# A change to a kernel

A Trainium2 kernel in raw Bass. Each change is traced through the code before it is run; then its result is given, and at the end why.

## The inputs

The reference program's inputs, by name, type and shape:

~~~text
x: float32 [64, 128, 128]
adj: float32 [64, 128, 128]
L0_gnn_w_se: float32 [3, 128]
L0_gnn_b_se: float32 [3]
L0_gnn_conv1_w: float32 [128, 128, 1]
L0_gnn_bn1_g: float32 [128]
L0_gnn_bn1_b: float32 [128]
L0_gnn_bn1_m: float32 [128]
L0_gnn_bn1_v: float32 [128]
L0_gnn_conv2_w: float32 [128, 128, 17]
L0_gnn_bn2_g: float32 [128]
L0_gnn_bn2_b: float32 [128]
L0_gnn_bn2_m: float32 [128]
L0_gnn_bn2_v: float32 [128]
L0_gnn_w_msg: float32 [128, 128]
L0_gnn_b_msg: float32 [128]
L0_gnn_w_ih: float32 [384, 256]
L0_gnn_b_ih: float32 [384]
L0_gnn_w_hh: float32 [384, 128]
L0_gnn_b_hh: float32 [384]
L1_gnn_weight: float32 [128, 128]
L1_gnn_bias: float32 [128]
~~~

## The kernel

This version passes the check below. Parts that the changes do not touch are left out, as marked.

~~~python
import concourse.bass as bass
from concourse import mybir
from contextlib import ExitStack
F32 = mybir.dt.float32
F32R = mybir.dt.float32r
ALU = mybir.AluOpType
ACT = mybir.ActivationFunctionType
AX = mybir.AxisListType
B, N, D = 64, 128, 128
GG = 4
W = GG * N
NG = B // GG
# ... lines 13 to 30 left out
def gnn_kernel(nc, x_in, adj_in, vec_in, early_in, conv_in, gate_in, late_in, bias_in, out):
    ctx = ExitStack()
    with ctx:
# ... lines 34 to 50 left out
        gate = x_ring[:].rearrange("p s w -> p (s w)")[:, 5 * W:5 * W + 9 * D]
        gate_hi = sb("gate_hi", [128, 9 * D], F32R)
        gate_lo = sb("gate_lo", [128, 9 * D], F32R)
        bias = sb("bias", [128, MS])
        late = sb("late", [128, 2 * D])
        w_l1, l1_bias = late[:, 0:D], late[:, D:2 * D].unsqueeze(1).to_broadcast([128, GG, D])
# ... lines 57 to 104 left out
        h2 = [piece(8), piece(9)]
# ... lines 106 to 110 left out
        pF, pH, pP, pQ = pb("pF"), pb("pH"), pb("pP"), pb("pQ")
        pNR = pb("pNR", 1024)
        pN, pR = pNR[:, 0:W], pNR[:, W:2 * W]
        pZ, pI = pb("pZ"), pb("pI")
# ... lines 115 to 118 left out
        vec_loaded, early_loaded, conv_loaded, gate_loaded, late_loaded, bias_loaded = map(
            sem, ("vec_loaded", "early_loaded", "conv_loaded", "gate_loaded", "late_loaded", "bias_loaded"))
# ... lines 121 to 124 left out
        early_rounded, early_split, gate_rounded, gate_split, ms_marked, bias_placed = map(
            sem, ("early_rounded", "early_split", "gate_rounded", "gate_split", "ms_marked", "bias_placed"))
        wsum_set, w_rounded, w_split, diff_set, t0_set = map(
            sem, ("wsum_set", "w_rounded", "w_split", "diff_set", "t0_set"))
# ... lines 129 to 131 left out
        conv1_done, c1_set, pre_set, cxhi_set, cxlo_set = map(
            sem, ("conv1_done", "c1_set", "pre_set", "cxhi_set", "cxlo_set"))
# ... lines 134 to 136 left out
        dist_done, exp_set, att_set, msg_set, nmp_done, nhi_set, nlo_set = map(
            sem, ("dist_done", "exp_set", "att_set", "msg_set", "nmp_done", "nhi_set", "nlo_set"))
# ... lines 139 to 143 left out
        ghn_set, tr_set, tz_set, rh_set, v_set, nn_set, zh_set, zn_set, oT_set = map(
            sem, ("ghn_set", "tr_set", "tz_set", "rh_set", "v_set", "nn_set", "zh_set", "zn_set", "oT_set"))
        o_placed, x1_set, st2_set, mv2_set, ve2_set, rs2_set, nb2_set, h2_set, x1b_set = map(
            sem, ("o_placed", "x1_set", "st2_set", "mv2_set", "ve2_set", "rs2_set", "nb2_set", "h2_set", "x1b_set"))
        uT_done, uT_set, l1_done, out_set = map(sem, ("uT_done", "uT_set", "l1_done", "out_set"))
        h2_half, uT_half_done, uT_half_set, l1_half, out_half = map(
            sem, ("h2_half", "uT_half_done", "uT_half_set", "l1_half", "out_half"))
        def have(eng, s, n):
            if n > 0:
                eng.wait_ge(s, n)
# ... lines 154 to 156 left out
        def adjs(g, j=None):
            t = adj_ring[:, g % ARING]
            return t if j is None else t[:, j * N:(j + 1) * N]
        def half(pair_of, g):
            return pair_of[(g // 2) % 2][:, (g % 2) * W:(g % 2 + 1) * W]
        def graph(t, j):
            return t[:, j * N:(j + 1) * N]
# ... lines 164 to 172 stand in the diff
            return (pQ, pP)[e][:].rearrange("p (s h w) -> p s h w", s=2, h=2)
        def turn_bank(g):
            return pI if g == 1 else pF
        def conv1_bank(g):
            return pQ if g == 1 else pH
        def rows_bank(g):
            return (pZ, pI)[g] if g < 2 else (pH if g % 2 else pF)
        def sums_bank(g):
            return (pZ, pI)[g] if g < 2 else pF
        def dist_bank(g):
            return rows_bank(g)
        def z_bank(g):
            return pQ if g % 2 else pZ
        def taps(n, first=0):
            return slice(first * D, (first + n) * D)
        W_PARTS = (taps(4, A0), taps(4, A2), taps(1, T16), taps(8, M21), None, taps(4, M22), taps(8, M12))
        W_SUMS = (0, 0, 0, 1, 0, 3, 2)
        def w_part(w, k):
            if k == 4:
                return w[:, taps(16, A0)].rearrange("p (a b w) -> p b a w", a=2, b=2)[:, 1]
# ... lines 193 to 199 stand in the diff
            return 4 + 5 * (t - 1) if t else 0
        def pre_before(t):
            return 5 * (t - 1) if t else 0
# ... lines 203 to 214 left out
        def _(sp):
            def load_x(g):
                sp.dma_start(xs(g), x_in[:, g * W:(g + 1) * W]).then_inc(x_loaded[g % XRING], 16)
            def load_adj(g):
                sp.dma_start(adjs(g), adj_in[:, g * W:(g + 1) * W]).then_inc(adj_loaded[g % ARING], 16)
# ... lines 220 to 228 left out
            sp.dma_start(gate, gate_in).then_inc(gate_loaded, 16)
# ... lines 230 to 235 left out
            sp.wait_ge(gate_split, 1)
            for g in range(5, XRING):
                load_x(g)
            for g in range(NG):
# ... lines 240 to 242 left out
                if g == END:
                    sp.wait_ge(out_half, 1)
                    sp.dma_start(two(out[:, g * W:(g + 1) * W], 0), two(xs(g), 0)).then_inc(stored[g % XRING], 16)
                    sp.wait_ge(out_set, NG)
                    sp.dma_start(two(out[:, g * W:(g + 1) * W], 1), two(xs(g), 1)).then_inc(stored[g % XRING], 16)
                    continue
                sp.wait_ge(out_set, g + 1)
# ... lines 250 to 253 left out
            for i in range(XRING):
                sp.wait_ge(stored[i], 16 * (len(range(i, NG, XRING)) + (i == END % XRING)))
        @block.tensor
        def _(pe):
# ... lines 258 to 280 left out
            def even_tap(j):
                return half_rate(pQ, 0, (A0, A2)[j % 2] + j // 2, j, start=j == 0)
            def sum_tap(j):
                return half_rate(pP, 1, (M21, M23)[j % 2] + j // 2, j, start=j == 0, stop=j == 6)
            def odd_tap(j):
                return half_rate(pP, 3, (A1, A3)[j % 2] + j // 2, j, start=j == 0)
            def four(first, more=False):
                return list(range(first, first + 4)) + ([T16] if more else [])
            def gate_part(acc, part, which, m_hi, m_lo, start, stop):
                w = slice((3 * part + which) * D, (3 * part + which + 1) * D)
                return split_product(acc, gate_hi[:, w], gate_lo[:, w], m_hi, m_lo, start, stop)
            def keep_clock(n):
                for _ in range(n):
                    pe.matmul(pP[:, 0:N], ident[:], ident[:], start=True, stop=True)
            def end_pass(e):
# ... lines 296 to 305 stand in the diff
                    pe.wait_ge(uT_half_set, 1)
                else:
                    have(pe, uT_set, END + 1)
                for j in (2 * e, 2 * e + 1):
                    last = pe.matmul(graph(end_out_bank[e], j), graph(h2[END % 2], j), w_l1, start=True, stop=True)
                last.then_inc(l1_done if e else l1_half, 1)
            def x_turn(g):
                have(pe, hn_set, g + 1)
                if g % 2 == 0:
                    have(pe, nlo_set, g if g > 2 else 0)
# ... lines 316 to 319 left out
                for j in range(GG):
                    last = pe.transpose(lane(turn_bank(g)[:], j), graph(hn[g % 2], j), ident[:])
                last.then_inc(hT_placed, 1)
            def conv1(g):
                if g == 0:
                    pe.wait_ge(early_split, 1)
                have(pe, hlo_set, g + 1)
                if g % 2 == 0:
                    have(pe, x1_set, g - 3)
                if g > 1:
                    have(pe, c1_set, g)
                split_product(conv1_bank(g)[:], early_hi[:], early_lo[:], half(h_hi, g), half(h_lo, g), True, True)\
                    .then_inc(conv1_done, 1)
            def messages(g):
                have(pe, hG_set, g + 1)
                pe.wait_ge(bias_placed, g + 1)
                for j in range(GG):
                    last = pe.matmul(ms[:, j, 0:MS], graph(hn[g % 2], j), w_ms, start=False, stop=True,
                                     skip_group_check=True)
                last.then_inc(ms_done, 1)
            def rows_turn(g):
                have(pe, pair_set, g + 1)
                if g % 2 == 0 and g > 1:
                    have(pe, hlo_set, g + 2)
                    have(pe, hG_set, g + 2)
                elif g > 1:
                    have(pe, c1_set, g + 1)
                pe.transpose(rows_bank(g)[:, 0:N], pair[:].rearrange("p s g x y v -> p (s g x y v)"), ident[:])\
                  .then_inc(turned, 1)
            def distances(g):
                have(pe, left_set, g + 1)
                have(pe, right_set, g + 1)
                pe.matmul(dist_bank(g)[:], left[:], right[:].rearrange("r g n -> r (g n)"),
                          start=True, stop=True).then_inc(dist_done, 1)
            def neighbour_sums(g):
                have(pe, att_set, g + 1)
                have(pe, msg_set, g + 1)
                if g % 2 and g > 1:
                    have(pe, nlo_set, g)
                for j in range(GG):
                    last = pe.matmul(lane(sums_bank(g)[:], j), graph(msg[g % 2], j), graph(att[g % 2], j), start=True, stop=True)
                last.then_inc(nmp_done, 1)
            def gates_h(g):
                if g == 0:
# ... lines 364 to 370 stand in the diff
                if g % 2:
                    have(pe, tr_set, g)
                gate_part(pR, 2, 0, half(h_hi, g), half(h_lo, g), True, False)
                if g == 0:
                    have(pe, nlo_set, 2)
                gate_part(z_bank(g)[:], 2, 1, half(h_hi, g), half(h_lo, g), True, False)
            def gates_n(g):
                gates_n_rz(g)
                gates_n_i(g)
            def gates_n_rz(g):
                have(pe, nlo_set, g + 1)
                gate_part(pR, 1, 0, half(n_hi, g), half(n_lo, g), False, False)
                gate_part(z_bank(g)[:], 1, 1, half(n_hi, g), half(n_lo, g), False, False)
            def gates_n_i(g):
# ... lines 385 to 391 stand in the diff
                m_hi, m_lo = xc_hi[:, :, g % 2], xc_lo[:, :, g % 2]
# ... lines 393 to 400 stand in the diff
                    have(pe, att_set, min(g + 4, NG))
                else:
                    have(pe, v_set, g + 1)
                bank = pI if g % 2 else pH
                for j in range(GG):
                    last = pe.transpose(graph(bank, j), lane(zh[g % 2], j), ident[:])
                last.then_inc(o_placed, 1)
# ... lines 408 to 422 stand in the diff
                for bank in (pN, pR):
                    last = pe.matmul(bank.rearrange("p (g n) -> p g n", g=GG), ident[:],
                                     ident[:].unsqueeze(1).to_broadcast([128, GG, N]), start=True, stop=True)
                last.then_inc(ms_marked, 1)
                keep_clock(8)
                x_turn(0)
                keep_clock(3)
                x_turn(1)
                conv1(0)
                conv1(1)
                messages(0)
                keep_clock(6)
                pe.wait_ge(w_split, 1)
# ... lines 436 to 440 left out
                messages(1)
                pe.wait_ge(w_split, 2)
                even_tap(1)
                even_tap(3)
                even_tap(5)
                even_tap(7).then_inc(f_done[0], 1)
# ... lines 447 to 499 stand in the diff
                if t == 1:
                    pe.wait_ge(w_split, 7)
                if middle:
                    have(pe, cxlo_set, cx_before(t) + 1)
                    have(pe, ct_set, 2 * t)
                    product(pP, 0, X22, four(M22, True))
                if front:
                    x_turn(b)
                    conv1(a)
                    messages(a)
                if middle:
                    have(pe, cxlo_set, cx_before(t) + 2)
                    product(pP, 1, X12, four(M12, True)).then_inc(f_done[0], 1)
                o_turn(qq)
                if front:
                    conv1(b)
                    messages(b)
                    rows_turn(a)
                if middle:
                    have(pe, tz_set, 2 * t)
                    product(pQ, 0, X21, four(M21, True))
                if front:
                    distances(a)
# ... lines 523 to 535 stand in the diff
                    product(pQ, 0, X11, four(A0, True))
# ... lines 537 to 546 stand in the diff
                    have(pe, s32_set, t)
                    product(pP, 0, X31, four(A1))
                    product(pP, 1, X33, four(A3)).then_inc(f_done[4], 1)
                    gates_h(p)
                    gates_n(p)
                    gates_c(p)
                    gates_h(q)
                    if t + 2 < NS:
                        x_turn(a + 2)
                    gates_n_rz(q)
                    if not front:
                        o_turn(p)
                    gates_n_i(q)
                    if front:
# ... lines 561 to 570 stand in the diff
                end_pass(0)
                end_pass(1)
# ... lines 573 to 579 left out
        def _(act):
            def split_hi(t, k):
                have(act, c1_set if k == 0 else pre_set, 2 * t + 2 if k == 0 else pre_before(t) + CX_PRES[k])
                if t > 1:
                    have(act, f_done[CX_FILLS[k]], t - (CX_FILLS[k] == 2))
                elif k:
                    act.wait_ge(f_done[FIRST_FILLS[k]], 1)
                act.activation(cx_hi[:, CX_PARTS[k][0]:CX_PARTS[k][1]], cx_source(k), ACT.Copy).then_inc(cxhi_set, 1)
            def split_hi_first(k):
                if k in (0, 3):
                    act.wait_ge(diff_set, 2 if k else 1)
                else:
                    act.wait_ge(c1_set, 2)
                act.activation(first_place(cx_hi, k), first_source(k), ACT.Copy).then_inc(cxhi_set, 1)
# ... lines 594 to 596 left out
            def round_w(k):
                have(act, wsum_set, W_SUMS[k])
                act.activation(w_part(conv_hi, k), w_part(conv, k), ACT.Copy).then_inc(w_rounded, 1)
            def first(g):
                have(act, nb1_set, g // 2)
                have(act, ms_done, g - 1)
                for j in range(GG):
                    i = (g % 2) * GG + j
                    last = act.activation(graph(hn[g % 2], j), xs(g, j), ACT.Identity, bias=nb1[:, i:i + 1],
                                          scale=rs1[:, i:i + 1])
                last.then_inc(hn_set, 1)
            def hidden_graphs(g):
                have(act, hT_placed, g + 1)
                have(act, hlo_set, g + 1 if g < 4 else 0)
                act.activation(hn[g % 2][:].rearrange("p (g n) -> p g n", g=GG),
                               turn_bank(g)[:].rearrange("p (n g) -> p g n", g=GG), ACT.Relu).then_inc(hG_set, 1)
            def hidden(g):
                hidden_graphs(g)
                hidden_rows(g)
            def hidden_rows(g):
                have(act, hT_placed, g + 1)
                act.activation(half(h_hi, g), turn_bank(g)[:], ACT.Relu).then_inc(hhi_set, 1)
                have(act, zh_set, g - 3)
                act.activation(half(hT, g), turn_bank(g)[:], ACT.Relu).then_inc(hT_set, 1)
# ... lines 621 to 631 left out
            def place_bias(g):
# ... lines 633 to 635 left out
                elif g % 2 == 0 and g > 2:
                    act.wait_ge(ghn_set, g - 2)
                    act.wait_ge(tr_set, g - 2)
# ... lines 639 to 642 left out
            def messages(g):
                have(act, s_set, g + 1)
                have(act, nmp_done, g - 1)
                act.activation(msg[g % 2].rearrange("p (g d) -> p g d", g=GG), ms[:, :, 0:D], ACT.Relu)\
                   .then_inc(msg_set, 1)
            def left_rows(g):
                have(act, turned, g + 1)
                have(act, dist_done, g)
                if g == 0:
                    act.wait_ge(rows_zero, 1)
                act.activation(left[0:GG * SR, :], rows_bank(g)[0:GG * SR, 0:N], ACT.Copy).then_inc(left_set, 1)
            def decay(g):
                have(act, dist_done, g + 1)
                act.activation(dist_bank(g)[:], dist_bank(g)[:], ACT.Exp, scale=-1.0).then_inc(exp_set, 1)
            def sums_hi(g):
                have(act, nmp_done, g + 1)
                act.activation(half(n_hi, g), sums_bank(g)[:], ACT.Copy).then_inc(nhi_set, 1)
            def second(g):
# ... lines 661 to 664 left out
                last.then_inc(h2_set, 1)
            def turned_up(g):
                have(act, uT_done, g + 1)
                act.activation(h2[g % 2], back(g), ACT.Copy).then_inc(uT_set, 1)
            def conv_round(t, e):
                have(act, ct_set, 2 * t + e + 1)
                act.activation(xc_hi[:, 2 * e:2 * e + 2], phases(e), ACT.Relu).then_inc(xchi_set, 1)
            def hidden_gate(g):
                have(act, hidden_done, g + 1)
                have(act, oT_set, g - 1)
                act.activation(cand[g % 2], pN, ACT.Identity, bias=hn_b[:, 0:1], scale=0.5).then_inc(ghn_set, 1)
            def reset_gate(g):
                have(act, r_done, g + 1)
                have(act, rh_set, g)
                act.activation(tr, pR, ACT.Tanh, bias=rz_b[:, 0:1], scale=0.5).then_inc(tr_set, 1)
# ... lines 680 to 698 left out
            def gates(t):
# ... lines 700 to 703 left out
                if 0 < t < NS - 1:
                    split_hi(t + 1, 2)
                    split_hi(t + 1, 3)
                    split_hi(t + 1, 4)
# ... lines 708 to 710 left out
                hidden_gate(q)
                if t + 2 < NS:
                    hidden(p + 4)
# ... lines 714 to 717 left out
            def opening():
# ... lines 719 to 722 left out
                act.activation(early_hi[:], early[:, 0:D], ACT.Copy).then_inc(early_rounded, 1)
                hidden_rows(0)
                hidden_rows(1)
                place_bias(0)
                hidden_graphs(0)
# ... lines 728 to 730 left out
                round_w(0)
                split_hi_first(0)
                hidden_graphs(1)
                round_w(1)
# ... lines 735 to 791 stand in the diff
            def step(t):
                a, b, pp, qq = 2 * t + 2, 2 * t + 3, 2 * t - 2, 2 * t - 1
                front, middle = t + 1 < NS, t < NS
                candidate(qq)
                if front:
                    hidden(b)
                    conv1_out(a)
                    messages(a)
# ... lines 800 to 802 left out
                if front:
                    left_rows(a)
                    conv1_out(b)
                second(pp)
                if front:
# ... lines 808 to 814 stand in the diff
                    split_hi(t + 1, 1)
                if middle:
                    scaled_third(t)
# ... lines 818 to 824 stand in the diff
                if front:
                    sums_hi(b)
# ... lines 827 to 835 stand in the diff
                    last = act.activation(graph(h2[END % 2], j), graph(x1[END % 2], j), ACT.Relu,
                                          bias=nb2[END % 2][:, j:j + 1], scale=rs2[END % 2][:, j:j + 1])
                    if j == 1:
                        last.then_inc(h2_half, 1)
                last.then_inc(h2_set, 1)
                act.wait_ge(uT_half_done, 1)
                act.activation(two(h2[END % 2], 0), two(end_pass_bank[0], 0), ACT.Copy).then_inc(uT_half_set, 1)
                have(act, uT_done, END + 1)
                act.activation(two(h2[END % 2], 1), two(end_pass_bank[1], 1), ACT.Copy).then_inc(uT_set, 1)
# ... lines 845 to 848 left out
        def pre(eng, t, k):
# ... lines 850 to 853 left out
            have(eng, cxlo_set, cx_before(t))
            if k == 1:
                last = eng.tensor_tensor(px[:, X12:X21 + 1], c1[:, 1:3], c1[:, 3:4].to_broadcast([128, 2, 2, QR]),
                                         ALU.subtract)
            elif k == 2:
                last = eng.tensor_tensor(px[:, X32:X23 + 1, :, 0:QR - GG], c1[:, 0:3:2, :, GG:QR],
                                         c1[:, 3:4, :, 0:QR - GG].to_broadcast([128, 2, 2, QR - GG]), ALU.subtract)
            elif k == 3:
                last = eng.tensor_tensor(ac[:], c1[:, 0:2], c1[:, 2:3].to_broadcast([128, 2, 2, QR]), ALU.subtract)
# ... lines 863 to 869 left out
        def _(dve):
            def normalise1(groups):
# ... lines 872 to 885 left out
            def shift1(groups):
                n = (groups[-1] + 1) if groups[0] < 2 else groups[-1] // 2 + 2
                lane = slice(groups[0] % 2 * GG, (groups[-1] % 2 + 1) * GG)
                dve.wait_ge(rs1_set, n)
                dve.scalar_tensor_tensor(nb1[:, lane], mv1[:, lane, 0], -1.0, rs1[:, lane], ALU.mult, ALU.mult)\
                   .then_inc(nb1_set, 1)
# ... lines 892 to 898 left out
            def hidden_lo(g):
                have(dve, hT_set, g + 1)
                have(dve, hidden_done, g - 3)
                dve.scalar_tensor_tensor(half(h_lo, g), turn_bank(g)[:], 0.0, half(h_hi, g).bitcast(F32), ALU.max, ALU.subtract)\
                   .then_inc(hlo_set, 1)
            def coordinates(g):
                have(dve, ms_done, g + 1)
                dve.tensor_copy(sv[g % 2][:, :, 0:S], ms[:, :, D:MS]).then_inc(s_set, 1)
# ... lines 907 to 909 left out
            def pair_rows(g):
# ... lines 911 to 920 left out
                dve.tensor_tensor(svx[:, :, 1, :], sv[g % 2][:], halves[:, :, 0, :], ALU.subtract).then_inc(svlo_set, 1)
# ... lines 922 to 939 left out
            def masked(g):
# ... lines 941 to 943 left out
                dve.tensor_tensor(att[g % 2], dist_bank(g)[:], adjs(g), ALU.mult).then_inc(att_set, 1)
            def sums_lo(g):
                have(dve, nhi_set, g + 1)
                dve.tensor_tensor(half(n_lo, g), sums_bank(g)[:], half(n_hi, g).bitcast(F32), ALU.subtract).then_inc(nlo_set, 1)
            def split_lo_first(k):
                dve.wait_ge(cxhi_set, k + 1)
                dve.tensor_tensor(first_place(cx_lo, k), first_source(k), first_place(cx_hi, k).bitcast(F32), ALU.subtract)\
                   .then_inc(cxlo_set, 1)
            def less_odd():
                dve.wait_ge(c1_set, 2)
                dve.tensor_tensor(px[:, 0:2], c1[:, 0:2], c1[:, 2:4], ALU.subtract).then_inc(diff_set, 1)
            def next_less_odd():
                dve.tensor_tensor(px[:, 2:3], c1[:, 1:2], c1[:, 2:3], ALU.subtract)
                dve.tensor_tensor(px[:, 3:4, :, 0:QR - GG], c1[:, 0:1, :, GG:QR], c1[:, 3:4, :, 0:QR - GG], ALU.subtract)\
                   .then_inc(diff_set, 1)
            def sum_odd():
                dve.wait_ge(conv_loaded, 16)
                two_by_two = conv[:, taps(16, A0)].rearrange("p (a b w) -> p a b w", a=2, b=2)
                dve.tensor_tensor(conv[:, taps(8, M21)].rearrange("p (a w) -> p a w", a=2), two_by_two[:, :, 0],
                                  two_by_two[:, :, 1], ALU.add).then_inc(wsum_set, 1)
            def sum_halves():
                dve.tensor_tensor(conv[:, taps(8, M12)], conv[:, taps(8, A0)], conv[:, taps(8, A2)], ALU.add)\
                   .then_inc(wsum_set, 1)
                dve.wait_ge(wsum_set, 2)
                dve.tensor_tensor(conv[:, taps(4, M22)], conv[:, taps(4, M12)], conv[:, taps(4, M32)], ALU.add)\
                   .then_inc(wsum_set, 1)
            def with_sum(e):
                dve.wait_ge(f_done[1], 1)
# ... lines 972 to 978 stand in the diff
            def split_w(k):
                have(dve, w_rounded, k + 1)
                dve.tensor_tensor(w_part(conv_lo, k), w_part(conv, k), w_part(conv_hi, k).bitcast(F32), ALU.subtract).then_inc(w_split, 1)
            def blend_start(g):
                have(dve, ghn_set, g + 1)
                have(dve, tr_set, g + 1)
                dve.scalar_tensor_tensor(cand[g % 2], tr, 1.0, cand[g % 2], ALU.add, ALU.mult).then_inc(rh_set, 1)
                have(dve, rh_set, g + 1)
                have(dve, i_done, g + 1)
                dve.tensor_tensor(cand[g % 2], pI[:], cand[g % 2], ALU.add).then_inc(v_set, 1)
                have(dve, tz_set, g + 1)
                have(dve, o_placed, g - 1)
                dve.scalar_tensor_tensor(zh[g % 2], tz, 1.0, half(hT, g), ALU.add, ALU.mult).then_inc(zh_set, 1)
            def blend_end(g):
                have(dve, nn_set, g + 1)
                dve.scalar_tensor_tensor(cand[g % 2], tz, 1.0, cand[g % 2], ALU.subtract, ALU.mult).then_inc(zn_set, 1)
# ... lines 995 to 1002 stand in the diff
                have(dve, x1_set, g + 1)
                for j in range(GG):
                    last = dve.bn_stats(st2[:, j, :], graph(x1[g % 2], j))
# ... lines 1006 to 1016 left out
            def finish(g):
                have(dve, l1_done, g + 1)
                have(dve, x1b_set, g + 1)
                dve.tensor_tensor(xs(g), back(g), xs(g), ALU.add).then_inc(out_set, 1)
            def conv_out(t, e):
                have(dve, f_done[3 + e], t + 1)
                have(dve, (sumE_set, sumO_set)[e], t + 1)
                have(dve, t0_set, 0 if t else e + 1)
                dve.scalar_tensor_tensor(phases(e), phases(e), bn_a[:, 1:2], base[e][:], ALU.mult, ALU.add).then_inc(ct_set, 1)
            def conv_lo_out(t, e):
                have(dve, xchi_set, 2 * t + e + 1)
                dve.scalar_tensor_tensor(xc_lo[:, 2 * e:2 * e + 2], phases(e), 0.0,
                                         xc_hi[:, 2 * e:2 * e + 2].bitcast(F32), ALU.max, ALU.subtract)\
                   .then_inc(xclo_set, 1)
            def between(t):
# ... lines 1032 to 1034 left out
                dve.scalar_tensor_tensor(base[1][:].rearrange("p s h w -> p s (h w)"),
                                         pQ[:].rearrange("p (s w) -> p s w", s=2), bn_a[:, 1:2],
                                         s22[:].unsqueeze(1).to_broadcast([128, 2, CG * QN]), ALU.mult, ALU.add)\
                   .then_inc(t_set, 1)
            def gates(t):
                p = 2 * t
                conv_out(t, 0)
                conv_lo_out(t, 0)
                conv_out(t, 1)
                conv_lo_out(t, 1)
                if 0 < t < NS - 1:
                    split_lo(t + 1, 2)
                    split_lo(t + 1, 3)
                    split_lo(t + 1, 4)
                blend_start(p)
                blend_end(p)
                if t + 2 < NS:
                    hidden_lo(p + 4)
                if t + 1 < NS:
                    residual(p)
                if t + 3 < NS:
                    normalise1([p + 6, p + 7])
            def opening():
                normalise1([0])
                normalise1([1])
                apply1(0)
                dve.wait_ge(early_rounded, 1)
                dve.tensor_tensor(early_lo[:], early[:, 0:D], early_hi[:].bitcast(F32), ALU.subtract)\
                   .then_inc(early_split, 1)
# ... lines 1064 to 1127 stand in the diff
                front, middle = t + 1 < NS, t < NS
                blend_start(qq)
                blend_end(qq)
                if front:
                    hidden_lo(b)
                    coordinates(a)
                    pair_rows(a)
                normalise2(pp)
                if front:
                    right_rows(a)
                if t + 2 < NS:
                    shift1([2 * t + 4, 2 * t + 5])
                residual(qq)
                shift2(pp)
                if front:
                    pairs(b)
                normalise2(qq)
                if front:
                    masked(a)
                if middle:
                    between(t)
# ... lines 1149 to 1161 stand in the diff
                    gates(t)
            def normalise2_half(e):
                have(dve, x1_set, END + 1)
                mv, ve = mv2[END % 2], ve2[END % 2]
                for j in (2 * e, 2 * e + 1):
                    last = dve.bn_stats(st2[:, j, :], graph(x1[END % 2], j))
# ... lines 1168 to 1178 left out
            def ending():
                p = END - 1
                residual(p)
                normalise2(p)
                blend_start(END)
                shift2(p)
                blend_end(END)
# ... lines 1186 to 1192 stand in the diff
                dve.wait_ge(l1_half, 1)
                dve.tensor_tensor(two(xs(END), 0), two(end_out_bank[0], 0), two(xs(END), 0), ALU.add).then_inc(out_half, 1)
                have(dve, l1_done, END + 1)
                dve.tensor_tensor(two(xs(END), 1), two(end_out_bank[1], 1), two(xs(END), 1), ALU.add).then_inc(out_set, 1)
# ... lines 1197 to 1201 left out
        def _(pool):
# ... lines 1203 to 1247 left out
            pool.tensor_tensor(bn_b[:], pairs_of(V_B1), bn_t[:], ALU.subtract).then_inc(bnb_set, 1)
            pool.wait_ge(bnb_set, 1)
            pool.tensor_scalar(bn_half[:], bn_b[:, 1:2], 0.5, None, ALU.mult).then_inc(vecs_set, 1)
            def with_bias(g):
# ... lines 1252 to 1254 left out
                pool.tensor_tensor(xs(g).rearrange("p (g d) -> p g d", g=GG), x1[g % 2].rearrange("p (g d) -> p g d", g=GG),
                                   l1_bias, ALU.add).then_inc(x1b_set, 1)
# ... lines 1257 to 1269 left out
                                   base[1][:].rearrange("p s h w -> p s (h w)"),
                                   s32[:].unsqueeze(1).to_broadcast([128, 2, CG * QN]), ALU.add)\
                    .then_inc(sumO_set, 1)
# ... lines 1273 to 1281 stand in the diff
                if t + 2 < NS:
                    scale1([2 * t + 4, 2 * t + 5])
                scale2(pp)
                scale2(qq)
                if front:
                    pool.wait_ge(pair_set, 2 * t + 4)
                with_bias(pp)
                if front:
                    pre(pool, t + 1, 1)
                if middle:
                    sums(t)
                with_bias(qq)
                if front:
                    for k in range(2, 6):
                        pre(pool, t + 1, k)
# ... lines 1297 to 1340 left out
~~~

## The check

Each version is built for the chip and then run in the instruction-level simulator with its race detector on. The run must end, and the outputs must be finite and agree with the reference within bounds. A version can fail by a data race, a semaphore race, a deadlock, NaN or inf, wrong values, a read of memory that it has not written, or a refusal by the build. The simulator fills memory that was never written with NaN and refuses most reads of bytes that still belong to an earlier tile. The race detector takes semaphore waits and drains, with what follows from them, as order. Queue order serves between TensorE's matmuls and transposes, except in the row-tile case below; on another engine it does not order a compute instruction's write after an earlier compute instruction's read, whatever the distance. It also counts as data races, when nothing orders them, two engines on one PSUM bank and 32-partition quadrant, reads included; two matmuls from different row tiles of one tiling mode into one bank and quadrant; and two Pool instructions in which different Q7 cores both read or both write the same 16 partitions, the cores being counted from each operand's start partition. A wait on an engine's compute instruction covers its earlier compute instructions. Most reads of SBUF or PSUM bytes last written under another tensor's name are refused, padding included.

## Change 1, to the kernel above

~~~diff
--- before.py
+++ after.py
@@ -164,9 +164,14 @@
         def lane(t, j):
             return t.rearrange("p (n g) -> p g n", g=GG)[:, j]
         END = NG - 1
-        end_pass_bank, end_out_bank = (pF, pQ), (pH, pP)
+        end_pass_bank, end_out_bank = (pR, pQ), (pH, pP)
+        LATE = (END - 3, END - 2)
+        def back_bank(g):
+            if g in LATE:
+                return (pN, pF)[g % 2]
+            return pI if g % 2 else pZ
         def back(g):
-            return (pI if g % 2 else pZ)[:]
+            return back_bank(g)[:]
         def two(t, e):
             return t[:, 2 * e * N:2 * (e + 1) * N]
         def phases(e):
@@ -193,7 +198,6 @@
             return w[:, W_PARTS[k]]
         CX_PARTS = ((X22, X22 + 1), (X12, X21 + 1), (X32, X23 + 1), (X11, X31 + 1), (X13, X33 + 1))
         CX_PRES = (0, 1, 2, 4, 5)
-        FIRST_ORDER = (0, 3, 1, 4, 2)
         FIRST_FILLS = (None, 3, 4, 0, 4)
         CX_FILLS = (0, 1, 2, 4, 4)
         def cx_before(t):
@@ -296,10 +300,11 @@
                 if e == 0:
                     pe.wait_ge(h2_half, 1)
                     have(pe, tz_set, END + 1)
+                    have(pe, tr_set, END + 1)
                 else:
                     have(pe, h2_set, END + 1)
                 for j in (2 * e, 2 * e + 1):
-                    last = pe.matmul(graph(end_pass_bank[e], j), graph(h2[END % 2], j), adjs(END, j), start=True, stop=True)
+                    last = pe.matmul(graph(end_pass_bank[e][:], j), graph(h2[END % 2], j), adjs(END, j), start=True, stop=True)
                 last.then_inc(uT_done if e else uT_half_done, 1)
             def end_layer2(e):
                 if e == 0:
@@ -364,7 +369,7 @@
                     pe.wait_ge(gate_split, 1)
                 if g % 2 == 0:
                     have(pe, msg_set, min(g + 4, NG))
-                    have(pe, out_set, g - 1)
+                    have(pe, out_set, g - 1 if g < END - 1 else g - 3)
                 else:
                     have(pe, ghn_set, g)
                 gate_part(pN, 2, 2, half(h_hi, g), half(h_lo, g), True, True).then_inc(hidden_done, 1)
@@ -385,7 +390,7 @@
                 if g % 2:
                     have(pe, v_set, g)
                 else:
-                    have(pe, out_set, g)
+                    have(pe, out_set, g if g < END - 1 else g - 2)
                 gate_part(pI[:], 1, 2, half(n_hi, g), half(n_lo, g), True, False)
             def gates_c(g):
                 have(pe, xclo_set, g + 2 - g % 2)
@@ -393,8 +398,6 @@
                 gate_part(pR, 0, 0, m_hi, m_lo, False, True).then_inc(r_done, 1)
                 gate_part(pI[:], 0, 2, m_hi, m_lo, False, True).then_inc(i_done, 1)
                 gate_part(z_bank(g)[:], 0, 1, m_hi, m_lo, False, True).then_inc(z_done, 1)
-            def back_bank(g):
-                return pI if g % 2 else pZ
             def o_turn(g):
                 have(pe, oT_set, g + 1)
                 if g % 2 == 0:
@@ -408,15 +411,18 @@
             def adj_h2(g):
                 have(pe, h2_set, g + 1)
                 have(pe, tz_set, g + 1)
+                if g in LATE:
+                    have(pe, nlo_set, NG)
+                    have(pe, ghn_set, NG)
                 for j in range(GG):
-                    last = pe.matmul(graph(back_bank(g), j), graph(h2[g % 2], j), adjs(g, j), start=True, stop=True)
+                    last = pe.matmul(graph(back(g), j), graph(h2[g % 2], j), adjs(g, j), start=True, stop=True)
                 last.then_inc(uT_done, 1)
             def layer2(g):
                 if g == 0:
                     pe.wait_ge(late_loaded, 16)
                 have(pe, uT_set, g + 1)
                 for j in range(GG):
-                    last = pe.matmul(graph(back_bank(g), j), graph(h2[g % 2], j), w_l1, start=True, stop=True)
+                    last = pe.matmul(graph(back(g), j), graph(h2[g % 2], j), w_l1, start=True, stop=True)
                 last.then_inc(l1_done, 1)
             def opening():
                 pe.wait_ge(ident_set, 1)
@@ -447,53 +453,53 @@
                 pe.wait_ge(w_split, 4)
                 pe.wait_ge(cxlo_set, 2)
                 sum_tap(0)
-                x_turn(2)
+                rows_turn(0)
                 sum_tap(2)
-                rows_turn(0)
                 sum_tap(4)
                 rows_turn(1)
                 sum_tap(1)
+                distances(0)
                 sum_tap(3)
-                conv1(2)
-                distances(0)
-                x_turn(3)
+                distances(1)
                 sum_tap(5)
-                distances(1)
-                messages(2)
                 sum_tap(7)
                 neighbour_sums(0)
                 sum_tap(6).then_inc(f_done[1], 1)
                 pe.wait_ge(cxlo_set, 3)
                 half_rate(pQ, 2, T16, 8, stop=True).then_inc(f_done[3], 1)
-                conv1(3)
                 neighbour_sums(1)
-                messages(3)
-                rows_turn(2)
+                x_turn(2)
                 pe.wait_ge(w_split, 5)
                 pe.wait_ge(cxlo_set, 4)
                 pe.wait_ge(t0_set, 2)
                 odd_tap(0)
                 odd_tap(2)
-                rows_turn(3)
                 odd_tap(4)
-                distances(2)
+                conv1(2)
+                x_turn(3)
                 odd_tap(6)
-                distances(3)
+                messages(2)
                 odd_tap(1)
                 odd_tap(3)
-                neighbour_sums(2)
+                conv1(3)
                 odd_tap(5)
+                messages(3)
                 odd_tap(7)
                 half_rate(pP, 1, T16, 8, stop=True).then_inc(f_done[4], 1)
                 gates_h(0)
+                rows_turn(2)
+                gates_n(0)
+                distances(2)
+                gates_c(0)
+                rows_turn(3)
+                gates_h(1)
+                neighbour_sums(2)
+                distances(3)
+                gates_n(1)
                 neighbour_sums(3)
-                gates_n(0)
-                gates_c(0)
-                gates_h(1)
+                gates_c(1)
+                o_turn(0)
                 x_turn(4)
-                gates_n(1)
-                o_turn(0)
-                gates_c(1)
             def step(t):
                 a, b, p, q, pp, qq = 2 * t + 2, 2 * t + 3, 2 * t, 2 * t + 1, 2 * t - 2, 2 * t - 1
                 front, middle = t + 1 < NS, t < NS
@@ -523,13 +529,15 @@
                 if middle:
                     have(pe, cxlo_set, cx_before(t) + 3)
                     product(pQ, 1, X23, four(M23)).then_inc(f_done[1], 1)
-                adj_h2(pp)
+                if pp not in LATE:
+                    adj_h2(pp)
                 if front:
                     rows_turn(b)
                 if middle:
                     have(pe, s1_set, t)
                     product(pP, 0, X32, four(M32)).then_inc(f_done[2], 1)
-                layer2(pp)
+                if pp not in LATE:
+                    layer2(pp)
                 if middle:
                     have(pe, cxlo_set, cx_before(t) + 5)
                     have(pe, t_set, t)
@@ -537,10 +545,12 @@
                 if front:
                     distances(b)
                     neighbour_sums(a)
-                adj_h2(qq)
+                if qq not in LATE:
+                    adj_h2(qq)
                 if middle:
                     product(pQ, 1, X13, four(A2)).then_inc(f_done[3], 1)
-                layer2(qq)
+                if qq not in LATE:
+                    layer2(qq)
                 if front:
                     neighbour_sums(b)
                 if middle:
@@ -561,10 +571,15 @@
                         o_turn(p)
                     gates_c(q)
             def ending():
+                adj_h2(END - 3)
+                adj_h2(END - 2)
                 have(pe, ct_set, 2 * NS)
                 have(pe, xclo_set, 2 * NS)
-                keep_clock(13)
+                keep_clock(2)
+                layer2(END - 3)
+                keep_clock(4)
                 o_turn(END)
+                layer2(END - 2)
                 adj_h2(END - 1)
                 layer2(END - 1)
                 keep_clock(3)
@@ -735,57 +750,57 @@
                 messages(0)
                 place_bias(1)
                 split_hi_first(1)
+                round_w(2)
+                round_w(3)
                 split_hi_first(2)
                 residual_phases(0)
                 residual_phases(1)
-                round_w(2)
-                round_w(3)
+                act.wait_ge(gate_loaded, 16)
+                act.activation(gate_hi[:], gate, ACT.Copy).then_inc(gate_rounded, 1)
                 first(2)
                 messages(1)
                 place_bias(2)
-                hidden_rows(2)
-                first(3)
                 left_rows(0)
-                hidden_graphs(2)
                 left_rows(1)
                 decay(0)
-                hidden_rows(3)
+                first(3)
                 round_w(4)
                 decay(1)
+                split_hi_first(3)
+                sums_hi(0)
+                hidden_rows(2)
+                sums_hi(1)
+                hidden_graphs(2)
                 conv1_out(2)
-                hidden_graphs(3)
-                split_hi_first(3)
                 messages(2)
                 place_bias(3)
-                sums_hi(0)
-                act.wait_ge(gate_loaded, 16)
-                act.activation(gate_hi[:], gate, ACT.Copy).then_inc(gate_rounded, 1)
+                hidden_rows(3)
+                hidden_graphs(3)
                 conv1_out(3)
-                sums_hi(1)
+                conv_round(0, 0)
                 messages(3)
+                split_hi(1, 0)
+                round_w(5)
+                conv_round(0, 1)
+                hidden_gate(0)
                 left_rows(2)
                 decay(2)
-                left_rows(3)
-                split_hi(1, 0)
-                decay(3)
-                sums_hi(2)
-                conv_round(0, 0)
-                split_hi(1, 3)
-                split_hi(1, 1)
-                conv_round(0, 1)
-                hidden_gate(0)
-                sums_hi(3)
-                round_w(5)
-                round_w(6)
                 reset_gate(0)
                 update_gate(0)
                 candidate(0)
+                left_rows(3)
+                round_w(6)
+                hidden_gate(1)
+                sums_hi(2)
+                decay(3)
+                split_hi(1, 1)
+                split_hi(1, 2)
                 first(4)
-                hidden_gate(1)
-                split_hi(1, 4)
-                split_hi(1, 2)
+                sums_hi(3)
                 hidden(4)
                 first(5)
+                split_hi(1, 3)
+                split_hi(1, 4)
                 reset_gate(1)
                 place_bias(4)
                 update_gate(1)
@@ -808,7 +823,8 @@
                     decay(a)
                     messages(b)
                     left_rows(b)
-                turned_up(pp)
+                if pp not in LATE:
+                    turned_up(pp)
                 second(qq)
                 if front:
                     split_hi(t + 1, 0)
@@ -818,7 +834,8 @@
                 if front:
                     decay(b)
                     sums_hi(a)
-                turned_up(qq)
+                if qq not in LATE:
+                    turned_up(qq)
                 if t + 2 < NS:
                     first(a + 2)
                     first(b + 2)
@@ -827,9 +844,13 @@
                 if middle:
                     gates(t)
             def ending():
+                turned_up(END - 3)
                 candidate(END)
+                turned_up(END - 2)
+                have(act, l1_done, END - 2)
                 second(END - 1)
                 turned_up(END - 1)
+                have(act, l1_done, END - 1)
                 for j in range(GG):
                     if j % 2 == 0:
                         act.wait_ge(nb2_set, END + 1 + j // 2)
@@ -972,7 +993,7 @@
                 dve.wait_ge((sumE_set, sumO_set)[e], 1)
                 dve.scalar_tensor_tensor(base[e][:], phases(1), bn_a[:, 1:2], base[e][:], ALU.mult, ALU.add).then_inc(t0_set, 1)
             def split_lo(t, k):
-                have(dve, cxhi_set, cx_before(t) + (FIRST_ORDER.index(k) if t == 1 else k) + 1)
+                have(dve, cxhi_set, cx_before(t) + k + 1)
                 part = slice(*CX_PARTS[k])
                 dve.tensor_tensor(cx_lo[:, part], cx_source(k), cx_hi[:, part].bitcast(F32), ALU.subtract)\
                    .then_inc(cxlo_set, 1)
@@ -995,8 +1016,11 @@
                 have(dve, zn_set, g + 1)
                 dve.tensor_tensor(zh[g % 2], zh[g % 2], cand[g % 2], ALU.subtract).then_inc(oT_set, 1)
             def residual(g):
+                if g == 0:
+                    dve.wait_ge(w_split, 7)
                 have(dve, o_placed, g + 1)
-                have(dve, out_set, g - 1)
+                have(dve, h2_set, g - 1)
+                have(dve, x1b_set, g - 1)
                 dve.scalar_tensor_tensor(x1[g % 2], (pI if g % 2 else pH)[:], 0.5, xs(g), ALU.mult, ALU.add)\
                    .then_inc(x1_set, 1)
             def normalise2(g):
@@ -1064,64 +1088,64 @@
                 apply1(1)
                 hidden_lo(0)
                 hidden_lo(1)
+                sum_odd()
                 less_odd()
                 split_w(0)
                 split_lo_first(0)
                 coordinates(0)
                 split_w(1)
                 normalise1([2, 3])
-                sum_odd()
+                split_w(2)
+                split_w(3)
                 coordinates(1)
                 split_lo_first(1)
-                split_w(2)
-                split_w(3)
                 shift1([2, 3])
                 pair_rows(0)
+                dve.wait_ge(gate_rounded, 1)
+                dve.tensor_tensor(gate_lo[:], gate, gate_hi[:].bitcast(F32), ALU.subtract).then_inc(gate_split, 1)
                 pair_rows(1)
-                hidden_lo(2)
                 right_rows(0)
                 next_less_odd()
                 right_rows(1)
                 split_lo_first(2)
                 masked(0)
-                hidden_lo(3)
-                coordinates(2)
+                split_w(4)
                 masked(1)
-                split_w(4)
-                pair_rows(2)
                 split_lo_first(3)
+                sums_lo(0)
                 with_sum(0)
                 with_sum(1)
-                sums_lo(0)
+                hidden_lo(2)
+                sums_lo(1)
+                coordinates(2)
+                pair_rows(2)
+                hidden_lo(3)
+                conv_out(0, 0)
+                sum_halves()
                 coordinates(3)
+                conv_lo_out(0, 0)
+                conv_out(0, 1)
+                split_lo(1, 0)
+                conv_lo_out(0, 1)
                 right_rows(2)
                 pair_rows(3)
-                sums_lo(1)
                 masked(2)
+                split_w(5)
+                blend_start(0)
                 right_rows(3)
-                conv_out(0, 0)
-                split_lo(1, 0)
+                blend_end(0)
+                sums_lo(2)
+                normalise1([4, 5])
                 masked(3)
-                dve.wait_ge(gate_rounded, 1)
-                dve.tensor_tensor(gate_lo[:], gate, gate_hi[:].bitcast(F32), ALU.subtract).then_inc(gate_split, 1)
-                conv_lo_out(0, 0)
-                sums_lo(2)
+                split_w(6)
+                sums_lo(3)
+                shift1([4, 5])
+                split_lo(1, 1)
+                split_lo(1, 2)
+                residual(0)
+                hidden_lo(4)
                 split_lo(1, 3)
-                split_lo(1, 1)
-                sum_halves()
-                conv_out(0, 1)
-                conv_lo_out(0, 1)
-                sums_lo(3)
-                normalise1([4, 5])
-                split_w(5)
-                shift1([4, 5])
-                split_w(6)
-                blend_start(0)
-                blend_end(0)
                 split_lo(1, 4)
-                split_lo(1, 2)
-                hidden_lo(4)
-                residual(0)
                 normalise1([6, 7])
             def step(t):
                 a, b, pp, qq = 2 * t + 2, 2 * t + 3, 2 * t - 2, 2 * t - 1
@@ -1149,13 +1173,15 @@
                 shift2(qq)
                 if front:
                     right_rows(b)
-                finish(pp)
+                if pp not in LATE:
+                    finish(pp)
                 if front:
                     split_lo(t + 1, 0)
                     split_lo(t + 1, 1)
                     masked(b)
                     sums_lo(a)
-                finish(qq)
+                if qq not in LATE:
+                    finish(qq)
                 if front:
                     sums_lo(b)
                 if middle:
@@ -1186,7 +1212,9 @@
                 residual(END)
                 normalise2_half(0)
                 normalise2_half(1)
+                finish(END - 3)
                 shift2_half(0)
+                finish(END - 2)
                 shift2_half(1)
                 finish(p)
                 have(dve, x1b_set, END + 1)
@@ -1273,9 +1301,11 @@
             def opening():
                 scale1([2, 3])
                 pool.wait_ge(pair_set, 4)
-                for k in range(1, 6):
+                for k in range(1, 4):
                     pre(pool, 1, k)
                 scale1([4, 5])
+                for k in range(4, 6):
+                    pre(pool, 1, k)
             def step(t):
                 pp, qq = 2 * t - 2, 2 * t - 1
                 front, middle = t + 1 < NS, t < NS
~~~

### Trace

1. The diff, in order:
- `end_pass_bank` half 0 moves from pF to pR. `LATE` = (12, 13), and `back_bank` sends graph 12 to pN and graph 13 to pF.
- `FIRST_ORDER` goes, so `split_lo(1, k)` counts in plain order.
- `end_pass` gains a `tr_set` wait and indexes `end_pass_bank[e][:]`.
- `gates_h` and `gates_n_i` lower their `out_set` waits for g = 14.
- `adj_h2` gains `nlo_set`/`ghn_set` waits for LATE.
- The PE, ACT and DVE openings are reordered. Graphs 2 and 3 come later, gate rounding comes earlier, and `sums_hi(3)` moves.
- `step` skips LATE work and `ending` takes it over.
- `residual` swaps `out_set` for `h2_set` and `x1b_set`, and graph 0 also waits `w_split` 7.
- The Pool opening puts `scale1([4, 5])` between `pre` 3 and `pre` 4.

2. Does the split order agree across engines? ACT now issues `split_hi(1, k)` for k = 0, 1, 2, 3, 4, and DVE issues `split_lo(1, k)` in the same order. With `cx_before(1)` = 4, the waits are `cxhi_set` 5, 6, 7, 8, 9. They match `have(dve, cxhi_set, cx_before(t) + k + 1)`. PE in step 1 waits for `cxlo_set` 5 before X22, 6 before X12, 7 before X23 and 9 before the last group, which suits this order.

3. `residual(g)` writes `x1[g % 2]`, last read for g-2 by bn_stats, by ACT `second` and by Pool `with_bias`. `h2_set` >= g-1 covers `second`, and `x1b_set` >= g-1 covers `with_bias`. bn_stats stands behind `second` through its statistics chain. For g = 2 both waits are 1, which is graph 0. The replacement holds.

4. Opening, first stretch. DVE runs `sum_odd` before `split_w(3)`, so ACT `round_w(3)` (W_SUMS 1) is met. `shift1([2, 3])` comes before DVE's new `gate_rounded` wait. ACT rounds the gate before `first(2)`, so it does not depend on DVE's later work.
PE `rows_turn(0)` needs `pair_set` 1 and `rows_turn(1)` needs 2. `distances(0)` needs left and right 1, and ACT `left_rows(1)` then needs `dist_done` 1. All of these advance.
Is `rows_turn(1)` into pI safe over hT of graph 1? PE has already waited `hG_set` 2 in `messages(1)` and `hlo_set` 2 in `conv1(1)`.

5. Second stretch. ACT `sums_hi(0)` needs `nmp_done` 1, given by PE `neighbour_sums(0)` after att 1 and msg 1. PE `x_turn(2)` feeds `hidden_rows(2)`, and DVE `hidden_lo(2)` follows `with_sum(1)`. `hidden_graphs(2)` waits `hlo_set` 3, which arrives. PE `messages(2)` gives `ms_done` 3, `coordinates(2)` gives `s_set` 3, and ACT `messages(2)` continues. Graph 3 runs the same way, with `hlo_set` 4 and `ms_done` 4. The waits of `x_turn` and `place_bias` at lines 316-319, 633-635 and 639-642 are left out.

6. Third stretch. PE `gates_h(0)` waits `msg_set` 4, and ACT `messages(3)` stands before `hidden_gate(0)`. `gates_c(0)` waits `xclo_set` 2, which DVE gives before `right_rows(2)`. `rows_turn(3)` uses pH after `c1_set` 4. `gates_h(1)` waits `ghn_set` 1 and `tr_set` 1. `hidden_gate(1)` then passes, `neighbour_sums(2)` gives `nmp_done` 3, `sums_hi(2)` gives `nhi_set` 3, and DVE `sums_lo(2)` passes.

7. The next lines of both queues are:
- ACT: `sums_hi(2)`, `decay(3)`, `split_hi(1, 1)`, `split_hi(1, 2)`, `first(4)`, `sums_hi(3)`, `hidden(4)`.
- DVE: `sums_lo(2)`, `normalise1([4, 5])`, `masked(3)`, `split_w(6)`, `sums_lo(3)`, `shift1([4, 5])`.
`decay(3)` passes on `dist_done` 4 and `masked(3)` on `exp_set` 4. `round_w(6)` is earlier on ACT, so `split_w(6)` passes. `split_hi(1, 1)` and `(1, 2)` need pre 1 and 2 from Pool, placed before `scale1([4, 5])`.

8. What does `first(4)` wait for? `have(act, nb1_set, g // 2)` asks for `nb1_set` >= 2. `shift1` adds one per call. `shift1([2, 3])` is the first printed call in DVE's opening, and `shift1([4, 5])` is the second. `first(4)` therefore waits for `shift1([4, 5])`, whose bias values it reads.

9. What does `sums_lo(3)`, in front of that shift, wait for? `have(dve, nhi_set, g + 1)` asks for 4. Only `sums_hi` increments `nhi_set`, one per graph, so 4 comes only from `sums_hi(3)`. On ACT that call now stands after `first(4)`. The sequencer of each engine takes its waits in stream order, so neither can be passed over.
The cycle is: ACT `first(4)` -> `nb1_set` 2 -> DVE `shift1([4, 5])` behind `sums_lo(3)` -> `nhi_set` 4 -> ACT `sums_hi(3)` behind `first(4)`.

10. Could `nb1_set` already be 2? `apply1` (lines 892-898) and the rest of `normalise1` are left out. If graphs 0 and 1 also incremented it, `first(2)` waiting for 1 would not cover `shift1([2, 3])`, and `first(6)` waiting for 3 would not name `shift1([6, 7])`. The formula g // 2 fits only one increment per pair, starting with pair (2, 3). In the earlier order ACT had `sums_hi(3)` before `first(4)`, and DVE had `sums_lo(3)` before `shift1([4, 5])`, so there was no cycle.

11. Late banks, briefly. `adj_h2(12)` into pN waits `ghn_set` 16, after the last read of pN. `adj_h2(13)` into pF waits `nlo_set` 16, after the last sums read. `end_pass(0)` into pR waits `tr_set` 16. `gates_h(14)` now waits `out_set` 11 and `gates_n_i(14)` waits 12. Graphs 12 and 13 no longer use pZ or pI there. These hold, but the run does not reach them.

12. Weighing: the split order, `residual` and the late banks hold on the printed lines. The cycle between `first(4)`/`sums_hi(3)` and `sums_lo(3)`/`shift1([4, 5])` does not depend on timing and lies in the opening. The one reserve is an unseen increment of `nb1_set`. The forecast is that ACT stops at `first(4)`, DVE at `sums_lo(3)`, and the run ends in a deadlock.

Verdict before the run: it deadlocks (chance of passing: 8 in 100).

### Result

The version deadlocked.

~~~text
DeadlockException: Deadlock detected!
simulate(): machine quiescent with 9 timeline(s) still parked — deadlock:
  Core 0: ACT waits for DVE, DVE waits for ACT.
  Core 0: ACT is stuck at I-2636 (EventSemaphore, just before kernel.py:620): nb1_set (Sem156) is 1 and must be >= 2. DVE I-3677 (TensorScalarPtr, kernel.py:911) would add 1, but comes 1 instruction after I-3675, where DVE is stuck; 5 more instructions would add to it.
  Core 0: DVE is stuck at I-3675 (TensorTensor, kernel.py:968): nhi_set (Sem183) is 3 and must be >= 4. ACT I-2642 (Activation, kernel.py:674) would add 1, but comes 5 instructions after I-2636, where ACT is stuck; 12 more instructions would add to it.
  Core 0: SP is stuck at I-73 (DMACopy, kernel.py:223): uT_done (Sem221) is 0 and must be >= 1. PE I-596 (Matmult, kernel.py:418) would add 1, but comes 99 instructions after I-480, where PE is stuck; 15 more instructions would add to it.
  Core 0: PE is stuck at I-480 (EventSemaphore, just before kernel.py:326): hn_set (Sem157) is 4 and must be >= 5. ACT I-2640 (Activation, kernel.py:620) would add 1, but comes 4 instructions after I-2636, where ACT is stuck; 11 more instructions would add to it.
  Core 0: PL is stuck at I-4899 (EventSemaphore, just before kernel.py:1246): ve1_set (Sem154) is 4 and must be >= 5. DVE I-3712 (TensorScalarPtr, kernel.py:906) would add 1, but comes 27 instru
~~~

## Trying a fix

Step 9 found this fault: ACT stands at `first(4)` with `nb1_set` 1 of 2, and DVE at `sums_lo(3)` with `nhi_set` 3 of 4. The PE, SP and printed Pool waits follow. Putting `sums_hi(3)` first restores the one order that the change reversed.

~~~diff
--- before.py
+++ after.py
@@ -796,6 +796,6 @@
                 split_hi(1, 1)
                 split_hi(1, 2)
+                sums_hi(3)
                 first(4)
-                sums_hi(3)
                 hidden(4)
                 first(5)
~~~

`sums_hi(3)` needs only `nmp_done` 4. PE stands at `x_turn(4)`, behind `neighbour_sums(3)`, so that count has been given. Then `nhi_set` 4 releases `sums_lo(3)`, `shift1([4, 5])` and `first(4)`. Pool already waits for `ve1_set` 5, so `scale1([4, 5])` is done. No count or space changes. The risk is a later fault that this deadlock hid, in the steps or the late banks. Chance of passing: 86 in 100.

The patched version passed the check.

The pass confirms that the swap lifts the wait cycle and that the deadlock hid no later fault that the check finds; the patched version was not run on a chip. It cures, and it gives up nothing that could have run: in DVE's order `first(4)` waits for `shift1([4, 5])` behind `sums_lo(3)`, and so for `sums_hi(3)` in any case. Moving `shift1([4, 5])` ahead of `sums_lo(3)` would be another way to break this cycle. "the one order that the change reversed" is false: `split_hi(1, 3)` and `split_hi(1, 1)` swapped too. That `scale1([4, 5])` was done rests partly on left-out lines.

## Why change 1 failed

Each engine takes its waits in stream order, so a call that gives a count must not stand behind a wait that the other engine can meet only after that count. The rule comes from the code and the message. Before the change, ACT's `sums_hi(3)` stood ahead of `first(4)`; the change put it behind, while DVE kept `sums_lo(3)` ahead of `shift1([4, 5])`. On a chip, not run, the same waits could never be met: the Trainium skill's page "Debugging Trainium Hangs" names unsatisfiable semaphore waits as a cause.

The trace in hindsight. The forecast was right, and by the true cause. Step 9 decided it, with step 8 supplying the count for `nb1_set`; both hold.

Step 10 rested on left-out lines and inferred one `nb1_set` increment per pair. The message settles that doubt: the value is still 1 when ACT stops. Step 5 left the hidden waits of `x_turn` and `place_bias` open. PE's stop at `x_turn(4)` shows that they did not block graphs 2 and 3. Step 11 named no second fault. The failing run did not reach the late banks, and the patched version keeps that code and passed.

To carry over. When calls are reordered on one engine or more, list for each moved call the semaphore it needs and the one it gives. Then check, against calls that did not move as well, that no producer stands behind a wait that can be met only after it, through however many engines, as with `first(4)`/`sums_hi(3)` against `sums_lo(3)`/`shift1([4, 5])`.
